# Attention-window kernel in raw Bass: moving the transposed-attention weight placement between engines and regrouping its semaphores around the shared PSUM bank

A Trainium2 kernel in raw Bass, reviewed for correctness before it was run.

## The reference

~~~python
import numpy as np
import jax
import jax.numpy as jnp
def _softmax(x, axis=-1):
    return jax.nn.softmax(x, axis=axis)
def _gelu(x):
    return jax.nn.gelu(x, approximate=True)
def _silu(x):
    return jax.nn.silu(x)
def _sigmoid(x):
    return jax.nn.sigmoid(x)
def _layernorm(x, axis=-1, eps=1e-05):
    m = jnp.mean(x, axis=axis, keepdims=True)
    v = jnp.var(x, axis=axis, keepdims=True)
    return (x - m) / jnp.sqrt(v + eps)
def _scatter_add(tgt, idx, src, axis=0):
    return tgt.at[idx].add(src)
def _segment_sum(src, seg, n):
    return jax.ops.segment_sum(src, seg, n)
kernel_name = 'mk_rec_standalone_d1_rec_r8_69d5db'
def setup_inputs(seed: int=0):
    np.random.seed(seed)
    _w = jnp.asarray
    def _rec_inputs():
        import jax
        import jax.numpy as jnp
        _rk = jax.random.key(seed)
        r_target_item = -9.80646e-05 + 1.00041 * jax.random.normal(jax.random.fold_in(_rk, 1), (2048, 64), jnp.float32)
        r_history_sequence = -9.97791e-05 + 0.999858 * jax.random.normal(jax.random.fold_in(_rk, 2), (2048, 200, 64), jnp.float32)
        r_mask = jax.random.randint(jax.random.fold_in(_rk, 3), (2048, 1, 200), 0, 2, jnp.int32)
        return (r_target_item, r_history_sequence, r_mask)
    r_target_item, r_history_sequence, r_mask = _rec_inputs()
    def _L0_rec_setup():
        import jax, jax.numpy as jnp
        import numpy as np
        INPUT_DIM = 64
        ATTN_DIM = 128
        SCALE = ATTN_DIM ** 0.5
        key = jax.random.key(seed)
        k1, k2, k3, k4, k5, k6, k7 = jax.random.split(key, 7)
        B, L = (1024, 200)
        target_item = jax.random.normal(k1, (B, INPUT_DIM), dtype=jnp.float32)
        history_sequence = jax.random.normal(k2, (B, L, INPUT_DIM), dtype=jnp.float32)
        mask = jax.random.randint(k3, (B, 1, L), 0, 2, dtype=jnp.int32)
        s = 1.0 / np.sqrt(INPUT_DIM)
        W_q = jax.random.normal(k4, (INPUT_DIM, ATTN_DIM), dtype=jnp.float32) * s
        W_k = jax.random.normal(k5, (INPUT_DIM, ATTN_DIM), dtype=jnp.float32) * s
        W_v = jax.random.normal(k6, (INPUT_DIM, ATTN_DIM), dtype=jnp.float32) * s
        W_o = jax.random.normal(k7, (ATTN_DIM, INPUT_DIM), dtype=jnp.float32) * (1.0 / np.sqrt(ATTN_DIM))
        return {'target_item': target_item, 'history_sequence': history_sequence, 'mask': mask, 'W_q': W_q, 'W_k': W_k, 'W_v': W_v, 'W_o': W_o}
    _L0_rec_all = _L0_rec_setup()
    _L0_rec_in = {k: v for k, v in _L0_rec_all.items() if k in ('W_q', 'W_k', 'W_v', 'W_o')}
    del _L0_rec_all
    return {'r_target_item': r_target_item, 'r_history_sequence': r_history_sequence, 'r_mask': r_mask, 'L0_rec_W_q': _L0_rec_in['W_q'], 'L0_rec_W_k': _L0_rec_in['W_k'], 'L0_rec_W_v': _L0_rec_in['W_v'], 'L0_rec_W_o': _L0_rec_in['W_o']}
def reference(r_target_item, r_history_sequence, r_mask, L0_rec_W_q, L0_rec_W_k, L0_rec_W_v, L0_rec_W_o):
    import jax
    import jax.numpy as jnp
    def _L0_rec_ref(target_item, history_sequence, mask, W_q, W_k, W_v, W_o):
        import jax, jax.numpy as jnp
        import numpy as np
        INPUT_DIM = 64
        ATTN_DIM = 128
        SCALE = ATTN_DIM ** 0.5
        Q = target_item @ W_q
        K = jnp.einsum('bld,da->bla', history_sequence, W_k)
        V = jnp.einsum('bld,da->bla', history_sequence, W_v)
        scores = jnp.einsum('ba,bla->bl', Q, K) / SCALE
        scores = scores * mask[:, 0, :].astype(scores.dtype)
        attention = jax.nn.relu(scores)
        out = jnp.einsum('bl,bla->ba', attention, V)
        out = out @ W_o + target_item
        return out
    y = _L0_rec_ref(r_target_item, r_history_sequence, r_mask, L0_rec_W_q, L0_rec_W_k, L0_rec_W_v, L0_rec_W_o)
    return y
_drawn_inputs = setup_inputs
def setup_inputs(seed=0):
    import zlib
    import numpy as np
    out = dict(_drawn_inputs(seed))
    spreads = {}
    factors = {}
    for name, (base, spread) in spreads.items():
        noise = np.random.default_rng([zlib.crc32(name.encode()), seed]).standard_normal(out[name].shape)
        drawn = base * np.exp(spread * noise) if base else spread * noise
        out[name] = jnp.asarray(drawn.astype(out[name].dtype))
    for name, factor in factors.items():
        out[name] = (out[name] * factor).astype(out[name].dtype)
    return out
~~~

## The kernel before

This version failed with a data race:

~~~text
PsumBankConflict: PSUM bank conflict (core 0): Activation READ(ps_misc) and the earlier DVE READ(ps_misc) both use PSUM bank 3, partitions 0-31, and nothing orders them: the earlier instruction is DVE instruction #27 and engine Activation is only synchronized with DVE instructions through #22. Two engines may not access one 2048-byte PSUM bank within the same 32-partition quadrant at the same time, reads included and whether or not their bytes overlap (here partitions 0-127 on DVE and 0-127 on Activation): the bank is one single-ported RAM per partition and the hardware does not arbitrate. On trn2 the NEFF runs to completion and NRT reports TRAINIUM_NC_ERROR_TYPE_PSUM_COLLISION (NRT_EXEC_COMPLETED_WITH_ERR, code 1004), a colliding read can return corrupted data and a colliding Activation or DVE write is mostly dropped; measured for every pairing of a PE write, an Activation read or write and a DVE read or write in one block, clean across quadrants and across banks. Order the two with a semaphore wait, or put them on different banks. (neuron-cc's scheduler fences such pairs, in a pass concourse does not run; Tile serializes the accesses to each PSUM bank.)
[cut]
~~~

~~~python
from contextlib import ExitStack
import concourse.bass as bass
from concourse import mybir
F32 = mybir.dt.float32
I32 = mybir.dt.int32
ALU = mybir.AluOpType
ACT = mybir.ActivationFunctionType
AX_X = mybir.AxisListType.X
P = 128
B, L, D, A = 2048, 200, 64, 128
SCALE = float(A) ** 0.5
WINDOWS = B // P
TILES, STEPS, PAIRS, PAR = 4, 4, 4, 2
TP = STEPS * PAIRS
L0, L1, LR = 128, 64, 8
COLS = P // TILES
CUTS = ((0, L0), (2 * L0, L1), (2 * (L0 + L1), LR))
C_ID, C_SELS, C_SELC, C_SELD, C_SELE, C_SEL1, C_SELR, C_END = 0, 128, 130, 138, 146, 148, 212, 244
ACT_FILLS = [(f"F{f}", s, bank) for s in range(STEPS) for f, bank in ((0, 0), (1, 1), (3, 0), (4, 1))]
ACT_N = len(ACT_FILLS)
DVE_FILLS = [("F2", 0, 0), ("F5", 0, 1), ("F2", 1, 0), ("F5", 1, 1), ("F2", 2, 0), ("F5", 2, 1),
             ("F2", 3, 0), ("CT", 3, 1), ("F5", 3, 0), ("OUT", 3, 1), ("FR", 3, 0)]
DVE_N = len(DVE_FILLS)
def attention_kernel(nc, target, history, mask, wq, wk, wv, wo, consts, out):
    with ExitStack() as ctx:
        def sb(name, shape, dt=F32):
            return ctx.enter_context(nc.sbuf_tensor(name, shape, dt))
        def bank(name):
            return ctx.enter_context(nc.psum_tensor(name, [P, 512], F32))
        def sem(name):
            return ctx.enter_context(nc.semaphore(name))
        hist = sb("hist", [P, STEPS, TILES, 2, 2 * L])
        h0 = sb("h0", [P, STEPS, TILES, PAIRS * P])
        h1 = sb("h1", [P, TILES, STEPS, 2 * P])
        hr = sb("hr", [P, TILES, P])
        rest = sb("rest", [P, TILES, TP, LR])
        g_all = sb("g_all", [P, B])
        g_cols = sb("g_cols", [P, TILES, STEPS, 2, COLS])
        tgt = sb("tgt", [P, WINDOWS, D])
        tgt_t = sb("tgt_t", [D, B])
        msk = sb("msk", [P, L], I32)
        const = sb("const", [P, C_END])
        w0 = sb("w0", [P, TILES, STEPS, COLS])
        w1 = sb("w1", [P, 2, TILES, COLS])
        wr = sb("wr", [P, TILES, COLS])
        msk_own = sb("msk_own", [P, 2 * L])
        masked = sb("masked", [P, 2 * L])
        att = sb("att", [P, 3 * P])
        picked = sb("picked", [P, 18, D])
        csum = sb("csum", [P, P])
        csum_t = sb("csum_t", [D, P])
        wq_s, wk_s, wv_s = sb("wq_s", [D, A]), sb("wk_s", [D, A]), sb("wv_s", [D, A])
        wo_s = sb("wo_s", [A, D])
        w_t = sb("w_t", [A, 3, D])
        m_score = sb("m_score", [D, 2, D])
        m_out = sb("m_out", [D, D])
        ps_score, ps_c0, ps_c1, ps_misc = bank("ps_score"), bank("ps_c0"), bank("ps_c1"), bank("ps_misc")
        ba = [bank("ba0"), bank("ba1")]
        bd = [bank("bd0"), bank("bd1")]
        ps_at = ps_misc[:, 0:3 * P]
        ps_cr = ps_misc[:, 3 * P:4 * P]
        ident = const[:, C_ID:C_ID + P]
        loaded = [sem(f"hist_loaded{s}") for s in range(STEPS)]
        small_loaded, tgt_loaded, msk_loaded = sem("small_loaded"), sem("tgt_loaded"), sem("msk_loaded")
        out_stored = sem("out_stored")
        zeroed = sem("zeroed")
        prep_pe, prep_done = sem("prep_pe"), sem("prep_done")
        g_placed = sem("g_placed")
        rest_copied = sem("rest_copied")
        scored = sem("scored")
        msk_placed, masked_done, att_ready = sem("msk_placed"), sem("masked_done"), sem("att_ready")
        at_done = sem("at_done")
        w0_placed, w1_placed = sem("w0_placed"), sem("w1_placed")
        ctx_done, ctx_read = sem("ctx_done"), sem("ctx_read")
        csum_ready = sem("csum_ready")
        act_filled, act_emptied = sem("act_filled"), sem("act_emptied")
        dve_filled, dve_emptied = sem("dve_filled"), sem("dve_emptied")
        def index(fills, name, s):
            return next(i for i, x in enumerate(fills) if x[0] == name and x[1] == s)
        def ge(eng, s, value):
            if not isinstance(value, int) or value > 0:
                eng.wait_ge(s, value)
        block = ctx.enter_context(nc.Block())
        @block.sync
        def _(sp):
            def value(x):
                return x if isinstance(x, int) else sp.snap(x)
            def load(block, s):
                sp.dma_start(hist[:, s].rearrange("p t q l -> p (t q l)"),
                             history[bass.ds(block, 1)].rearrange("o p n -> (o p) n")).then_inc(loaded[s], 16)
            def load_mask(row):
                sp.dma_start(msk[:], mask[bass.ds(row, P), :]).then_inc(msk_loaded, 16)
            def store(w, row):
                sp.dma_start(out[bass.ds(row, P), :], tgt[:, bass.ds(w, 1), :].rearrange("p o d -> p (o d)")).then_inc(out_stored, 16)
            def window(w):
                last = w - 1
                for s in range(STEPS):
                    if s == STEPS - 1:
                        row, placed = value(w * P), value(w)
                        sp.wait_ge(msk_placed, placed)
                        load_mask(row)
                    block = value(w * STEPS + s)
                    filled = value(last * DVE_N + index(DVE_FILLS, "F5", s) + 1)
                    sp.wait_ge(dve_filled, filled)
                    load(block, s)
            for dst, src in ((wq_s, wq), (wk_s, wk), (wv_s, wv), (wo_s, wo), (const, consts)):
                sp.dma_start(dst[:], src).then_inc(small_loaded, 16)
            sp.dma_start(tgt[:], target.rearrange("(w p) d -> p w d", p=P)).then_inc(tgt_loaded, 16)
            for s in range(STEPS):
                load(s, s)
            load_mask(0)
            window(1)
            with sp.Fori(2, WINDOWS) as w:
                window(w)
                w2, row = value(w - 2), value((w - 2) * P)
                complete = value((w - 1) * DVE_N + index(DVE_FILLS, "OUT", STEPS - 1) + 1)
                sp.wait_ge(dve_emptied, complete)
                store(w2, row)
            sp.wait_ge(dve_emptied, (WINDOWS - 1) * DVE_N + index(DVE_FILLS, "OUT", STEPS - 1) + 1)
            store(WINDOWS - 2, (WINDOWS - 2) * P)
            sp.wait_ge(dve_emptied, WINDOWS * DVE_N + 2)
            store(WINDOWS - 1, (WINDOWS - 1) * P)
            sp.wait_ge(out_stored, 16 * WINDOWS)
        @block.gpsimd
        def _(pool):
            nc.gpsimd.memset(g_cols[:], 0.0).then_inc(zeroed, 1)
            nc.gpsimd.memset(w0[:], 0.0).then_inc(zeroed, 1)
        @block.scalar
        def _(act):
            def place_g(w):
                for par in range(PAR):
                    rows = slice(par * D, (par + 1) * D)
                    if isinstance(w, int):
                        src = g_all[rows, w * P:(w + 1) * P]
                    else:
                        src = g_all[rows, bass.ds(w * P, P)]
                    src = src.rearrange("p (t u i r) -> p t u i r", t=TILES, u=STEPS * 2, i=2)[:, :, :, :, par]
                    flat = g_cols[rows].rearrange("p t s q c -> p t (s q c)")
                    dst = bass.AP(flat.tensor, flat.offset + par,
                                  [flat.ap[0], [STEPS * 2 * COLS, TILES], [COLS + 4, STEPS * 2], [2, 2]])
                    last = nc.scalar.copy(dst, src)
                last.then_inc(g_placed, 1)
            def place_mask(w):
                act.wait_ge(msk_loaded, (w + 1) * 16)
                ge(act, masked_done, w)
                at = 0
                for cut, n in CUTS:
                    for i in range(2):
                        last = nc.scalar.activation(msk_own[:, cut + i * n:cut + (i + 1) * n], msk[:, at:at + n], ACT.Copy,
                                                    scale=const[:, C_SELS + i:C_SELS + i + 1])
                    at += n
                last.then_inc(msk_placed, 1)
            def copy_rest(w, s):
                act.wait_ge(loaded[s], (w + 1) * 16)
                if s == 0:
                    ge(act, dve_filled, w * DVE_N)
                nc.scalar.copy(rest[:, :, s * PAIRS:(s + 1) * PAIRS, :].rearrange("p t (q i) l -> p t q (i l)", i=2),
                               hist[:, s, :, :, 2 * (L0 + L1):2 * L]).then_inc(rest_copied, 1)
            def window(w, more):
                k = 0
                for name, s, b in ACT_FILLS:
                    if name == "F0" and s == STEPS - 1 and more:
                        act.wait_ge(scored, w + 1)
                        place_g(w + 1)
                    if name == "F3":
                        copy_rest(w, s)
                        if s == 0:
                            place_mask(w)
                    if name == "F3" and s == STEPS - 1:
                        act.wait_ge(at_done, w + 1)
                        flat = w0[:].rearrange("p t s c -> p (t s c)")
                        dst = bass.AP(flat.tensor, flat.offset,
                                      [flat.ap[0], [STEPS * COLS, TILES], [COLS + 8, STEPS], [1, 8]])
                        nc.scalar.activation(dst, ps_at[:, 0:P].rearrange("p (t s k) -> p t s k", t=TILES, s=STEPS),
                                             ACT.Relu).then_inc(w0_placed, 1)
                    k += 1
                    act.wait_ge(act_filled, w * ACT_N + k)
                    if name == "F4":
                        dst = h1[:, 0:2, s, :]
                        src = ba[b][:].rearrange("p (t n) -> p t n", t=2)
                    else:
                        dst = h0[:, s, int(name[1]), :]
                        src = ba[b][:]
                    nc.scalar.copy(dst, src).then_inc(act_emptied, 1)
            act.wait_ge(zeroed, 2)
            act.wait_ge(small_loaded, 16 * 5)
            act.wait_ge(prep_done, 4)
            place_g(0)
            window(0, True)
            with act.Fori(1, WINDOWS - 1) as w:
                window(w, True)
            window(WINDOWS - 1, False)
        @block.vector
        def _(dve):
            dve.wait_ge(prep_pe, 1)
            nc.vector.tensor_copy(w_t[:].rearrange("a k d -> a (k d)"), ba[0][:, 0:3 * D]).then_inc(prep_done, 1)
            dve.wait_ge(prep_pe, 2)
            nc.vector.tensor_scalar(m_score[:], ba[1][0:D, 0:D].rearrange("p (o d) -> p o d", o=1).broadcast_to([D, 2, D]),
                                    1.0 / SCALE, None, ALU.mult)
            nc.vector.tensor_copy(m_out[:], ba[1][0:D, D:2 * D]).then_inc(prep_done, 1)
            for q in range(4):
                dve.wait_ge(prep_pe, 3 + q)
                r = nc.vector.tensor_copy(tgt_t[:, q * 512:(q + 1) * 512], (ba + bd)[q][0:D, :])
            r.then_inc(prep_done, 1)
            for q in range(4):
                dve.wait_ge(prep_pe, 7 + q)
                r = nc.vector.tensor_copy(g_all[:, q * 512:(q + 1) * 512], (ba + bd)[q][:])
            r.then_inc(prep_done, 1)
            def window(w, sums):
                base, fills = w * DVE_N, DVE_FILLS
                def empty(name, s):
                    i = index(fills, name, s)
                    b = fills[i][2]
                    dve.wait_ge(dve_filled, base + i + 1)
                    if name == "F2":
                        op = nc.vector.tensor_copy(h0[:, s, 2, :], bd[b][:])
                    elif name == "F5":
                        op = nc.vector.tensor_copy(h1[:, 2:4, s, :], bd[b][:].rearrange("p (t n) -> p t n", t=2))
                    elif name == "FR":
                        op = nc.vector.tensor_copy(hr[:].rearrange("p t n -> p (t n)"), bd[b][:])
                    elif name == "CT":
                        op = nc.vector.tensor_copy(csum_t[:], bd[b][0:D, 0:P])
                    op.then_inc(dve_emptied, 1)
                for s in range(STEPS - 1):
                    empty("F2", s)
                    if s == STEPS - 2 and sums:
                        pick(w)
                    empty("F5", s)
                s = STEPS - 1
                dve.wait_ge(scored, w + 1)
                dve.wait_ge(msk_placed, w + 1)
                nc.vector.tensor_tensor(masked[:], ps_score[:, 0:2 * L], msk_own[:], ALU.mult).then_inc(masked_done, 1)
                dve.wait_ge(masked_done, w + 1)
                for k, (cut, n) in enumerate(CUTS):
                    a, b = (masked[:, cut + i * n:cut + (i + 1) * n].rearrange("p (o l) -> p o l", o=1).broadcast_to([P, P // n, n])
                            for i in range(2))
                    op = nc.vector.tensor_tensor(att[:, k * P:(k + 1) * P].rearrange("p (o l) -> p o l", l=n), a, b, ALU.add)
                op.then_inc(att_ready, 1)
                empty("F2", s)
                empty("CT", s)
                dve.wait_ge(at_done, w + 1)
                for sp_ in range(2):
                    nc.vector.scalar_tensor_tensor(
                        out=w1[:, sp_], in0=ps_at[:, P:2 * P].rearrange("p (t c) -> p t c", t=TILES), scalar=0.0,
                        in1=const[:, C_SEL1 + sp_ * COLS:C_SEL1 + (sp_ + 1) * COLS].rearrange("p (o c) -> p o c", o=1).broadcast_to([P, TILES, COLS]),
                        op0=ALU.max, op1=ALU.mult)
                nc.vector.scalar_tensor_tensor(
                    out=wr[:], in0=ps_at[:, 2 * P:3 * P].rearrange("p (t c) -> p t c", t=TILES), scalar=0.0,
                    in1=const[:, C_SELR:C_SELR + COLS].rearrange("p (o c) -> p o c", o=1).broadcast_to([P, TILES, COLS]),
                    op0=ALU.max, op1=ALU.mult).then_inc(w1_placed, 1)
                empty("F5", s)
                finish(w, base + index(fills, "OUT", s) + 1)
                empty("FR", s)
            def pick(w):
                dve.wait_ge(ctx_done, w)
                for at, n, ps, c in ((0, 8, ps_c0[:], C_SELC), (8, 8, ps_c1[:], C_SELD), (16, 2, ps_cr, C_SELE)):
                    r = nc.vector.tensor_tensor(picked[:, at:at + n, :], ps.rearrange("p (k d) -> p k d", d=D),
                                                const[:, c:c + n].rearrange("p (k o) -> p k o", o=1).broadcast_to([P, n, D]),
                                                ALU.mult)
                    r.then_inc(ctx_read, 1)
                dve.wait_ge(ctx_read, w * 3)
                nc.vector.tensor_reduce(csum[:, 0:D], picked[:].rearrange("p k d -> p d k"), AX_X, ALU.add).then_inc(csum_ready, 1)
            def finish(w, filled):
                dve.wait_ge(dve_filled, filled)
                if isinstance(w, int) and w == 0:
                    nc.vector.tensor_copy(picked[:, 0, :], bd[1][:, 0:D]).then_inc(dve_emptied, 1)
                    return
                last = w - 1
                t = tgt[:, last, :] if isinstance(last, int) else tgt[:, bass.ds(last, 1), :].rearrange("p o d -> p (o d)")
                op = nc.vector.tensor_tensor(t, bd[1][:, 0:D], t, ALU.add)
                op.then_inc(dve_emptied, 1)
            nc.vector.memset(csum[:], 0.0).then_inc(csum_ready, 1)
            window(0, False)
            with dve.Fori(1, WINDOWS) as w:
                window(w, True)
            pick(WINDOWS)
            n = WINDOWS * DVE_N
            dve.wait_ge(dve_filled, n + 1)
            nc.vector.tensor_copy(csum_t[:], bd[1][0:D, 0:P]).then_inc(dve_emptied, 1)
            finish(WINDOWS, n + 2)
        @block.tensor
        def _(pe):
            pe.wait_ge(small_loaded, 16 * 5)
            for k, m in enumerate((wq_s, wk_s, wv_s)):
                r = nc.tensor.transpose(ba[0][:, k * D:(k + 1) * D], m[:], ident[0:D, 0:D])
            r.then_inc(prep_pe, 1)
            pe.wait_ge(prep_done, 1)
            nc.tensor.matmul(ba[1][0:D, 0:D], w_t[:, 0, :], w_t[:, 1, :], start=True, stop=True)
            nc.tensor.matmul(ba[1][0:D, D:2 * D], w_t[:, 2, :], wo_s[:], start=True, stop=True).then_inc(prep_pe, 1)
            pe.wait_ge(prep_done, 2)
            pe.wait_ge(tgt_loaded, 16)
            for q in range(4):
                for j in range(4):
                    r = nc.tensor.transpose((ba + bd)[q][0:D, j * P:(j + 1) * P], tgt[:, q * 4 + j, :], ident)
                r.then_inc(prep_pe, 1)
            pe.wait_ge(prep_done, 3)
            for q in range(4):
                nc.tensor.matmul((ba + bd)[q][:], m_score[:].rearrange("p o d -> p (o d)"),
                                 tgt_t[:, q * 512:(q + 1) * 512], start=True, stop=True).then_inc(prep_pe, 1)
            def score(w, s, q):
                if q == 0:
                    pe.wait_ge(loaded[s], (w + 1) * 16)
                if s == 0 and q == 0:
                    pe.wait_ge(g_placed, w + 1)
                    ge(pe, masked_done, w)
                for t in range(TILES):
                    r = nc.tensor.matmul(ps_score[t * COLS:(t + 1) * COLS, 0:2 * L], g_cols[:, t, s, q, :],
                                         hist[:, s, t, q, :],
                                         start=(s == 0 and q == 0), stop=(s == STEPS - 1 and q == 1),
                                         tile_position=(0, t * COLS))
                if s == STEPS - 1 and q == 1:
                    r.then_inc(scored, 1)
            def sum0(w, s):
                pe.wait_ge(act_emptied, (w - 1) * ACT_N + 4 * s + 3)
                pe.wait_ge(dve_emptied, dve_prev(w, "F2", s))
                for t in range(TILES):
                    nc.tensor.matmul(ps_c0[t * COLS:(t + 1) * COLS, :], w0[:, t, s, :], h0[:, s, t, :],
                                     start=(s == 0), stop=(s == STEPS - 1), tile_position=(0, t * COLS))
            def sum1(w, j):
                pe.wait_ge(act_emptied, (w - 1) * ACT_N + 4 * (2 * j + 2))
                pe.wait_ge(dve_emptied, dve_prev(w, "F5", 2 * j + 1))
                for t in range(TILES):
                    nc.tensor.matmul(ps_c1[t * COLS:(t + 1) * COLS, :], w1[:, j, t, :],
                                     h1[:, t, 2 * j:2 * j + 2, :].rearrange("p s n -> p (s n)"),
                                     start=(j == 0), stop=(j == 1), tile_position=(0, t * COLS))
            def sum_rest(w):
                pe.wait_ge(dve_emptied, w * DVE_N)
                for t in range(TILES):
                    r = nc.tensor.matmul(ps_cr[t * COLS:(t + 1) * COLS, :], wr[:, t, :], hr[:, t, :],
                                         start=True, stop=True, tile_position=(0, t * COLS))
                r.then_inc(ctx_done, 1)
            def dve_prev(w, name, s):
                return (w - 1) * DVE_N + index(DVE_FILLS, name, s) + 1
            def weights_placed(w):
                pe.wait_ge(w0_placed, w)
                pe.wait_ge(w1_placed, w)
                ge(pe, ctx_read, (w - 1) * 3)
            def act_bank(w, name, s):
                i = index(ACT_FILLS, name, s)
                ge(pe, act_emptied, w * ACT_N + i - 1)
                return ba[ACT_FILLS[i][2]]
            def dve_bank(w, name, s):
                fills = DVE_FILLS
                i = index(fills, name, s)
                b = fills[i][2]
                before = [k for k in range(i) if fills[k][2] == b]
                if before:
                    value = w * DVE_N + before[-1] + 1
                else:
                    value = w * DVE_N - b
                ge(pe, dve_emptied, value)
                return bd[b]
            def turn0(w, s, t):
                ps = dve_bank(w, "F2", s) if t == 2 else act_bank(w, f"F{t}", s)
                for r in range(PAIRS):
                    op = nc.tensor.transpose(ps[:, r * P:(r + 1) * P], hist[:, s, t, r // 2, r % 2 * L0:(r % 2 + 1) * L0], ident)
                op.then_inc(dve_filled if t == 2 else act_filled, 1)
            def turn1(w, s, half):
                if half:
                    pe.wait_ge(rest_copied, w * STEPS + s + 1)
                ps = dve_bank(w, "F5", s) if half else act_bank(w, "F4", s)
                for k in range(4):
                    t, c = 2 * half + k // 2, k % 2
                    op = nc.tensor.transpose(ps[:, k * P:(k + 1) * P], hist[:, s, t, c, 2 * L0:2 * (L0 + L1)], ident)
                op.then_inc(dve_filled if half else act_filled, 1)
            def turn_rest(w):
                pe.wait_ge(rest_copied, (w + 1) * STEPS)
                ps = dve_bank(w, "FR", STEPS - 1)
                for t in range(TILES):
                    op = nc.tensor.transpose(ps[:, t * P:(t + 1) * P], rest[:, t, :, :].rearrange("p r l -> p (r l)"), ident)
                op.then_inc(dve_filled, 1)
            def turn_weights(w):
                pe.wait_ge(att_ready, w + 1)
                for k in range(len(CUTS)):
                    op = nc.tensor.transpose(ps_at[:, k * P:(k + 1) * P], att[:, k * P:(k + 1) * P], ident)
                op.then_inc(at_done, 1)
            def csum_turn(w, b):
                pe.wait_ge(csum_ready, w + 1)
                nc.tensor.transpose(b[:, 0:P], csum[:], ident).then_inc(dve_filled, 1)
            def out_product(b, emptied):
                pe.wait_ge(dve_emptied, emptied)
                nc.tensor.matmul(b[:, 0:D], csum_t[:], m_out[:], start=True, stop=True).then_inc(dve_filled, 1)
            def window(w, sums, more):
                for s in range(STEPS):
                    last = s == STEPS - 1
                    ahead = (lambda q: score(w, s + 1, q)) if not last else (lambda q: score(w + 1, 0, q))
                    if s == 0 and sums:
                        weights_placed(w)
                    if sums:
                        if s == 0:
                            sum0(w, 0)
                        elif s == 1:
                            sum0(w, 1)
                        elif s == 2:
                            sum0(w, 3)
                            sum1(w, 1)
                            sum_rest(w)
                    for t in (0, 1, 2):
                        turn0(w, s, t)
                    if sums:
                        if s == 0:
                            sum1(w, 0)
                        elif s == 1:
                            sum0(w, 2)
                    if last:
                        csum_turn(w, dve_bank(w, "CT", s))
                    if last:
                        turn_weights(w)
                    if more or not last:
                        ahead(0)
                    turn0(w, s, 3)
                    turn1(w, s, 0)
                    turn1(w, s, 1)
                    if last:
                        out_product(dve_bank(w, "OUT", s), w * DVE_N + index(DVE_FILLS, "CT", s) + 1)
                        turn_rest(w)
                    if more or not last:
                        ahead(1)
            pe.wait_ge(prep_done, 4)
            score(0, 0, 0)
            score(0, 0, 1)
            window(0, False, True)
            with pe.Fori(1, WINDOWS - 1) as w:
                window(w, True, True)
            window(WINDOWS - 1, True, False)
            w = WINDOWS
            weights_placed(w)
            for s in range(STEPS):
                sum0(w, s)
            sum1(w, 0)
            sum1(w, 1)
            sum_rest(w)
            n = w * DVE_N
            csum_turn(w, bd[1])
            out_product(bd[1], n + 1)
def constants():
    import numpy as np
    c = np.zeros((P, C_END), np.float32)
    p = np.arange(P)
    c[:, C_ID:C_ID + P] = np.eye(P)
    b = p % COLS
    s, pr, par = b // 8, b // 2 % PAIRS, b % 2
    c[p, C_SELS + pr % 2] = 1
    c[p, C_SELC + pr * 2 + par] = 1
    c[p, C_SELD + (s % 2) * 4 + (pr // 2) * 2 + par] = 1
    c[p, C_SELE + par] = 1
    col = np.arange(COLS)
    for j in range(2):
        c[:, C_SEL1 + j * COLS:C_SEL1 + (j + 1) * COLS] = (col // 16 == j) & (col // 2 % 2 == (p // L1)[:, None])
    c[:, C_SELR:C_SELR + COLS] = col // 2 == (p // LR)[:, None]
    return c
def kernel(**inputs):
    import numpy as np
    import concourse.bacc as bacc
    from concourse.bass_utils import run_bass_kernel_spmd
    nc = bacc.Bacc("TRN2", target_bir_lowering=False, num_devices=1)
    hist = np.asarray(inputs["r_history_sequence"]).reshape(WINDOWS, TILES, STEPS, 2, 2, PAR, L, D)
    hist = hist.transpose(0, 2, 5, 7, 1, 3, 4, 6)
    laid, at = [], 0
    for _, n in CUTS:
        laid.append(hist[..., at:at + n].reshape(WINDOWS * STEPS, P, TILES, 2, 2 * n))
        at += n
    hist = np.concatenate(laid, axis=-1).reshape(WINDOWS * STEPS, P, TILES * 2 * 2 * L)
    arrays = {
        "target": np.ascontiguousarray(inputs["r_target_item"]),
        "history": hist,
        "mask": np.ascontiguousarray(inputs["r_mask"]).reshape(B, L),
        "wq": np.ascontiguousarray(inputs["L0_rec_W_q"]),
        "wk": np.ascontiguousarray(inputs["L0_rec_W_k"]),
        "wv": np.ascontiguousarray(inputs["L0_rec_W_v"]),
        "wo": np.ascontiguousarray(inputs["L0_rec_W_o"]),
        "consts": constants(),
    }
    args = [nc.dram_tensor(n, a.shape, mybir.dt.from_np(a.dtype), kind="ExternalInput").ap() for n, a in arrays.items()]
    out = nc.dram_tensor("out", (B, D), F32, kind="ExternalOutput").ap()
    attention_kernel(nc, *args, out)
    r = run_bass_kernel_spmd(nc, [arrays], core_ids=[0])
    return r.results[0]["out"]
~~~

## The change

The kernel processes 16 windows of 128 targets. It scores the history on TensorE, masks and adds the two halves on VectorE, transposes the attention into `ps_at`, and spreads the rectified result into the block-sparse weights `w0`, `w1` and `wr` for the next window's sums. This version makes VectorE the only non-TensorE user of the `ps_misc` bank. The `w0` placement moves from a ScalarE Relu to a VectorE `tensor_scalar` with max against 0. One semaphore, `weights_placed`, replaces the two earlier ones, and the transposes into `ps_at` also wait for the context reads from the same bank.

~~~diff
--- before.py
+++ after.py
@@ -69,9 +69,9 @@
         rest_copied = sem("rest_copied")
         scored = sem("scored")
         msk_placed, masked_done, att_ready = sem("msk_placed"), sem("masked_done"), sem("att_ready")
         at_done = sem("at_done")
-        w0_placed, w1_placed = sem("w0_placed"), sem("w1_placed")
+        weights_placed = sem("weights_placed")
         ctx_done, ctx_read = sem("ctx_done"), sem("ctx_read")
         csum_ready = sem("csum_ready")
         act_filled, act_emptied = sem("act_filled"), sem("act_emptied")
         dve_filled, dve_emptied = sem("dve_filled"), sem("dve_emptied")
@@ -165,15 +165,8 @@
                     if name == "F3":
                         copy_rest(w, s)
                         if s == 0:
                             place_mask(w)
-                    if name == "F3" and s == STEPS - 1:
-                        act.wait_ge(at_done, w + 1)
-                        flat = w0[:].rearrange("p t s c -> p (t s c)")
-                        dst = bass.AP(flat.tensor, flat.offset,
-                                      [flat.ap[0], [STEPS * COLS, TILES], [COLS + 8, STEPS], [1, 8]])
-                        nc.scalar.activation(dst, ps_at[:, 0:P].rearrange("p (t s k) -> p t s k", t=TILES, s=STEPS),
-                                             ACT.Relu).then_inc(w0_placed, 1)
                     k += 1
                     act.wait_ge(act_filled, w * ACT_N + k)
                     if name == "F4":
                         dst = h1[:, 0:2, s, :]
@@ -191,8 +184,9 @@
                 window(w, True)
             window(WINDOWS - 1, False)
         @block.vector
         def _(dve):
+            dve.wait_ge(zeroed, 2)
             dve.wait_ge(prep_pe, 1)
             nc.vector.tensor_copy(w_t[:].rearrange("a k d -> a (k d)"), ba[0][:, 0:3 * D]).then_inc(prep_done, 1)
             dve.wait_ge(prep_pe, 2)
             nc.vector.tensor_scalar(m_score[:], ba[1][0:D, 0:D].rearrange("p (o d) -> p o d", o=1).broadcast_to([D, 2, D]),
@@ -238,17 +232,21 @@
                 op.then_inc(att_ready, 1)
                 empty("F2", s)
                 empty("CT", s)
                 dve.wait_ge(at_done, w + 1)
+                flat = w0[:].rearrange("p t s c -> p t (s c)")
+                dst = bass.AP(flat.tensor, flat.offset, [flat.ap[0], [STEPS * COLS, TILES], [COLS + 8, STEPS], [1, 8]])
+                nc.vector.tensor_scalar(dst, ps_at[:, 0:P].rearrange("p (t s k) -> p t s k", t=TILES, s=STEPS),
+                                        0.0, None, ALU.max)
                 for sp_ in range(2):
                     nc.vector.scalar_tensor_tensor(
                         out=w1[:, sp_], in0=ps_at[:, P:2 * P].rearrange("p (t c) -> p t c", t=TILES), scalar=0.0,
                         in1=const[:, C_SEL1 + sp_ * COLS:C_SEL1 + (sp_ + 1) * COLS].rearrange("p (o c) -> p o c", o=1).broadcast_to([P, TILES, COLS]),
                         op0=ALU.max, op1=ALU.mult)
                 nc.vector.scalar_tensor_tensor(
                     out=wr[:], in0=ps_at[:, 2 * P:3 * P].rearrange("p (t c) -> p t c", t=TILES), scalar=0.0,
                     in1=const[:, C_SELR:C_SELR + COLS].rearrange("p (o c) -> p o c", o=1).broadcast_to([P, TILES, COLS]),
-                    op0=ALU.max, op1=ALU.mult).then_inc(w1_placed, 1)
+                    op0=ALU.max, op1=ALU.mult).then_inc(weights_placed, 1)
                 empty("F5", s)
                 finish(w, base + index(fills, "OUT", s) + 1)
                 empty("FR", s)
             def pick(w):
@@ -330,11 +328,10 @@
                                          start=True, stop=True, tile_position=(0, t * COLS))
                 r.then_inc(ctx_done, 1)
             def dve_prev(w, name, s):
                 return (w - 1) * DVE_N + index(DVE_FILLS, name, s) + 1
-            def weights_placed(w):
-                pe.wait_ge(w0_placed, w)
-                pe.wait_ge(w1_placed, w)
+            def before_sums(w):
+                pe.wait_ge(weights_placed, w)
                 ge(pe, ctx_read, (w - 1) * 3)
             def act_bank(w, name, s):
                 i = index(ACT_FILLS, name, s)
                 ge(pe, act_emptied, w * ACT_N + i - 1)
@@ -370,8 +367,9 @@
                     op = nc.tensor.transpose(ps[:, t * P:(t + 1) * P], rest[:, t, :, :].rearrange("p r l -> p (r l)"), ident)
                 op.then_inc(dve_filled, 1)
             def turn_weights(w):
                 pe.wait_ge(att_ready, w + 1)
+                ge(pe, ctx_read, w * 3)
                 for k in range(len(CUTS)):
                     op = nc.tensor.transpose(ps_at[:, k * P:(k + 1) * P], att[:, k * P:(k + 1) * P], ident)
                 op.then_inc(at_done, 1)
             def csum_turn(w, b):
@@ -384,9 +382,9 @@
                 for s in range(STEPS):
                     last = s == STEPS - 1
                     ahead = (lambda q: score(w, s + 1, q)) if not last else (lambda q: score(w + 1, 0, q))
                     if s == 0 and sums:
-                        weights_placed(w)
+                        before_sums(w)
                     if sums:
                         if s == 0:
                             sum0(w, 0)
                         elif s == 1:
@@ -423,9 +421,9 @@
             with pe.Fori(1, WINDOWS - 1) as w:
                 window(w, True, True)
             window(WINDOWS - 1, True, False)
             w = WINDOWS
-            weights_placed(w)
+            before_sums(w)
             for s in range(STEPS):
                 sum0(w, s)
             sum1(w, 0)
             sum1(w, 1)
~~~

## The check

The check is the build for the chip, then a run in the instruction-level simulator with its race detector on. The run must end, and the outputs must be finite and agree with the reference within bounds. The ways it can end:

A. it passes
B. a data race: two accesses to the same memory (SBUF, PSUM or DRAM) that nothing orders, a PSUM bank conflict among them
C. a semaphore race: a wait that different increments can meet, or an increment or clear that is not ordered with a wait and can change what the wait sees
D. deadlock or hang: instructions wait on each other for ever, whether the build finds the cycle, the simulator stops, or the run times out
E. NaN or inf turns up in an output or on the way
F. wrong values: finite, but they differ from the reference by more than the check allows
G. a read of memory that was never written or still holds another tile's data, or an access out of bounds
H. the build refuses the kernel: no space, an operand or instruction that the hardware rules do not allow, or a check of the builder such as low-precision accumulation
I. the chip stops the program with an error

## The review, before the run

**ps_misc (bank of `ps_at` and `ps_cr`).**
- ScalarE no longer reads this bank. TensorE writes it in `turn_weights` and `sum_rest`. VectorE reads it in the `w0`/`w1`/`wr` ops and in `pick`.
- Write to read: VectorE has `dve.wait_ge(at_done, w + 1)` before the weights and `dve.wait_ge(ctx_done, w)` before `pick`.
- Read to write: `sum_rest(w)` follows `before_sums(w)`, which waits `weights_placed >= w`. That increment sits on `wr`, the last `ps_at` read of window w-1.
- `turn_weights(w)` has `ge(pe, ctx_read, w * 3)`. `pick` starts at window 1 and adds 3 each time, so the count is exactly 3w after `pick(w)`.
- `start=True` in `sum_rest` clears bits in the bank but not data, and `ps_at` has already been consumed by then. Safe.

**w0.**
- The Pool memset is ordered by the new `dve.wait_ge(zeroed, 2)`.
- TensorE reads `w0` in `sum0(w, 0..3)`, all issued before `turn_weights(w)`, so `at_done` covers write-after-read.
- The next reads wait on `weights_placed`. VectorE completes in order, so one increment on `wr` covers `w0`, both `w1` halves and `wr`.
- The AP offset is `t*128 + s*40 + k`, at most 384+120+7 = 511 of 512. Column s*8+k matches the row order.

**Names.** `weights_placed` is now a semaphore. The old function of that name is `before_sums`, and both calls changed.

**Other PSUM banks.**
- `ps_score` is rewritten by `score(w+1,0,0)` only after `masked_done >= w+1`.
- `ps_c0` and `ps_c1` are rewritten after `ctx_read >= 3(w-1)`.
- `ba`: fill i waits for i-1 empties, which is the same bank two fills back.
- `bd`: with no earlier fill of that bank in the window, the wait is `w * DVE_N - b`. FR (index 10) was last in bank 0 and OUT (index 9) last in bank 1, so 11w and 11w-1 are right.

**Counts.**
- VectorE fills per window are F2,F5 three times, then F2, CT, F5, OUT, FR. TensorE issues them in that order: 11.
- ScalarE fills are 16. The tail adds two VectorE fills (n+1, n+2) and SP waits for `WINDOWS * DVE_N + 2`.
- `csum_ready` is 1 from the memset plus one per pick, and `csum_turn(w)` waits w+1.
- Stores: 14 in the loop plus 2 give 256 on `out_stored`.

**Buffers across windows.**
- `h0[:, s]` of window w-1 is read by `sum0(w, s)` before TensorE issues `turn0(w, s)`; s=2 and s=3 are issued one step early.
- `sum1(w,0)` precedes `turn1(w,0)`, and `sum1(w,1)` precedes `turn1(w,2)`.
- `hist[:, s]` reloads after F5 of that step, and F5 itself waits on `rest_copied`.
- `rest` is rewritten after `dve_filled >= 11w`.
- `g_cols` waits on `scored`, `msk_own` on `masked_done`, and `msk` on `msk_placed`. All safe.

**Deadlock.** ScalarE loses a wait. The new TensorE wait needs `pick(w)`, which depends on `sum_rest(w)` in step 2, earlier in TensorE order. `csum_turn` already needed `pick(w)`, so no cycle is added. SP issues `load(w+1, 0)` once F5 of step 0 is turned, before TensorE needs it in step 3.

**Semaphore races.** Each compute semaphore has one incrementing engine. `loaded[s]` and `msk_loaded` have one DMA in flight at a time. `small_loaded` is waited only at its full 80.

**Same-engine VectorE reads after writes.** `masked` and `picked` are fenced by `masked_done` and `ctx_read`. The new `tensor_scalar` output is not read on VectorE.

**Values.** Max with 0 equals Relu. Selector columns agree with b = 32t+8s+4q+2i+par in the host layout. `w1` picks i, `C_SELD` picks (s%2, q, par) and `C_SELE` picks par. `csum` is zeroed before window 0, whose output product goes to a dummy slot.

**Build.** The `tensor_scalar` call has the same form as the one for `m_score`, with one PSUM input and three free dims. PSUM stays at eight banks.

**Least trust:** the windows inside `Fori`. The earlier run stopped in window 0, so register-valued waits and the sums were not exercised there. The arithmetic above holds for them, and the `ps_misc` handovers are the tightest part.

Chances: A 86%, B 5%, C 2%, D 2%, E 1%, F 2%, G 1%, H 1%, I 0%.

Forecast: A.

## The result

The version passed the check.

## Why

The earlier run fixes the fault that had to go. Activation read `ps_misc` (bank 3) while "the earlier instruction is DVE instruction #27", with Activation synchronized only "through #22". Counting VectorE data instructions from 1 gives:
- eleven preparation ops and the `csum` memset;
- window 0's six F2/F5 copies (13–18);
- `masked` (19), three `att` adds (20–22), F2, CT, and two `w1` ops (25, 26);
- `wr` (27).

So #22 carries `att_ready`, and #27 is the last weight op of window 0. ScalarE's Relu and VectorE's weight ops were both released by `at_done`, and nothing ordered them against each other.

**One reader engine.** The Relu is now `nc.vector.tensor_scalar(dst, ps_at[:, 0:P]...`, in the queue that issues `w1` and `wr`. ScalarE no longer touches the bank, so that pair cannot occur. Another ScalarE wait on `at_done` would not have helped, because VectorE was released by the same event.

**TensorE against VectorE in that bank.** Weight reads follow `dve.wait_ge(at_done, w + 1)`. `sum_rest(w)` rewrites the bank after `before_sums(w)`, which waits for `weights_placed` to reach w. The single increment per window sits on `wr`, the last `ps_at` read. On an earlier op, or with the `w0` op after `wr`, it would not by itself cover every read of `ps_at` and every weight write. A second order covers them here: `turn_rest(w-1)`, earlier in TensorE's code, waits through `dve_bank` for `dve_emptied` to reach 11(w-1) + 9, the emptying of step 3's F5, which VectorE issues after `wr`.

**`ps_cr`.** `pick(w)` reads it and `turn_weights(w)` writes the same bank next. The new `ge(pe, ctx_read, w * 3)` states this order: `pick` adds 3 per window from window 1, giving 3w. It repeats an existing order. `csum_turn(w)` stands earlier in TensorE's code and waits for `csum_ready` at w+1, which `pick(w)` raises only after `dve.wait_ge(ctx_read, w * 3)`. It therefore adds no cycle.

**`w0`.** Pool's memset precedes VectorE's write by `dve.wait_ge(zeroed, 2)`. A longer chain exists too: ScalarE waits for `zeroed`, then `g_placed`, TensorE's scores, and `scored`. The old message shows the detector follows such chains, since Activation knew of #22 only through TensorE. All `sum0(w, s)` reads stand before `turn_weights(w)`, so `at_done` protects the rewrite. The pattern's last element is 3·128 + 3·40 + 7 = 511 of 512, and s·40 + k is column s·8 + k of step s. A stride of `COLS` instead of `COLS + 8` would have put every step's weights in columns 0–7, giving wrong sums.

**The name.** TensorE's old helper was called `weights_placed`. Left under that name, it would have shadowed the new semaphore and been passed to `pe.wait_ge` itself. It is now `before_sums`, at both calls.

The pass covers all 16 windows, register-valued waits and the tail included. It does not show which edits were necessary. Versions without the `zeroed` wait, the new `ctx_read` wait or the `weights_placed` wait were not run; by the chains above all three look redundant. Whether the cut part of the old report named other conflicts is not known.

## On a chip

The pass shows that the simulator's detector found every conflicting pair ordered and that the values agree; no run on a chip is shown. The Trainium skill's PSUM page says the hardware does not arbitrate a bank, so on silicon the `ps_misc` handovers rest on `at_done`, `ctx_done`, `weights_placed` and `ctx_read`, and the counts that repeat them, firing at completion, as that page says of increments attached to engine instructions. Timing on silicon is not shown.

## The review in hindsight

The forecast was right. The deciding step was to treat `ps_misc` as one bank with two tenants, `ps_at` and `ps_cr`, and to check each handover with its count: "ScalarE no longer reads this bank", then `weights_placed >= w` before `sum_rest` and 3w on `ctx_read` before `turn_weights`. It also checked that the single increment on `wr` covers `w0`, and that the AP ends at 511 of 512.

One small gap: it credits the memset order to "the new `dve.wait_ge(zeroed, 2)`" without noting that `scored` already carries it through ScalarE and TensorE. It noticed that "`csum_turn` already needed `pick(w)`", but used this only against deadlock and did not say that the added `ctx_read` wait repeats an order already present. Its remark that the earlier run stopped in window 0 is correct; counting VectorE instructions to #27 would have shown it on the page.

## What to carry to other kernels

When two tensors share a PSUM bank, list every engine that touches the bank, reads included, and find an order for each pair of accesses from different engines within the same 32-partition quadrant. Two consumers released by the same semaphore are not ordered with each other by it. Moving one consumer into the other's queue removes that cross-engine pair; then check that the remaining increment sits on the last instruction it must cover, and that the buffer's earlier initialisation and later readers are ordered with the new engine.
